# A change to a kernel

A Trainium2 kernel in raw Bass. Each change is traced through the code before it is run; then its result is given, and at the end why.

## The inputs

From the reference program:

~~~python
kernel_name = 'mk_decoder_preln_d1_seqx_r4_4d487b'
~~~

The reference program's inputs, by name, type and shape:

~~~text
x: float32 [8, 256, 256]
ctx_1024: float32 [8, 256, 256]
itok_SxS2_0_2016: int32 [256, 256]
L0_attn_Wq: float32 [256, 256]
L0_attn_Wk: float32 [256, 256]
L0_attn_Wv: float32 [256, 256]
L0_attn_Wo: float32 [256, 256]
L0_attn_gw: float32 [1, 16]
L0_attn_sw: float32 [1, 16]
L0_xattn_igate_w: float32 [8, 768]
L0_xattn_igate_b: float32 [8]
L0_xattn_fgate_w: float32 [8, 768]
L0_xattn_fgate_b: float32 [8]
L0_xattn_rpe: float32 [2017, 256]
L0_xattn_ln_w: float32 [256]
L0_xattn_ln_b: float32 [256]
L0_ffn_rn_g: float32 [256]
L0_ffn_rn_b: float32 [256]
L0_ffn_router_w: float32 [8, 256]
L0_ffn_router_b: float32 [8]
L0_ffn_ln_g: float32 [8, 256]
L0_ffn_ln_b: float32 [8, 256]
L0_ffn_w1: float32 [8, 256, 1024]
L0_ffn_b1: float32 [8, 1024]
L0_ffn_w2: float32 [8, 1024, 256]
L0_ffn_b2: float32 [8, 256]
~~~

## The kernel

This version passes the check below. Parts that the changes do not touch are left out, as marked.

~~~python
from contextlib import ExitStack
import numpy as np
import concourse.bass as bass
from concourse import mybir
from concourse.bass import ds
F32 = mybir.dt.float32
I32 = mybir.dt.int32
ALU = mybir.AluOpType
ACT = mybir.ActivationFunctionType
AX = mybir.AxisListType.X
P = 128
B, S, D = 8, 256, 256
T = B * S // P
HA, DA = 16, 16
HX, DX = 8, 32
E, I = 8, 1024
KC = D // P
HC = HA // KC
XC = HX // KC
LN_EPS = 1e-5
MLSTM_EPS = 1e-6
C_ID, C_TRI, C_TRIREV, C_ONE, C_BLK = 0, 128, 256, 384, 512
# ... lines 23 to 25 left out
NT = 2 * B * S // P + E * (P - 1) // P
NBLK = 257
GRP = 8
NBUF = 86
NPT, LAG = 4, 3
NTURNED = 6
GG = 2
LEAD = 6
NMIX = P // GRP
U_W = 17536
NPETR, NSIDE, NSECOND, NLATE, NTAIL, NE1 = 6, 10, 8, 8, 4, 4
LATE = NPETR + NSIDE + NSECOND
NSPARE = LATE + NLATE + NTAIL + NE1
NKEPT, NAGAIN = 16, 8
NFULL = NBUF + NSPARE
NFIRST = NFULL + NKEPT
# ... lines 42 to 44 left out
PITCH = P + 1
KH_W = 2 * HX * B * PITCH
QP, NQP = 16, 3
QL = 16
# ... lines 49 to 81 left out
class Chain:
    def __init__(self, eng, sem, base=0):
        self.eng, self.sem, self.n, self.base = eng, sem, 0, base
    def __call__(self, ins):
        self.n += 1
        ins.then_inc(self.sem, 1)
        self.eng.wait_ge(self.sem, self.base + self.n)
def build(nc, x_d, ctx_d, ctxr_d, idx_d, cst_d, wqT_d, wkT_d, wvT_d, woT_d, wk_d, gw_d, sw_d, wg_d, gb_d,
          rpe_d, lnw_d, lnb_d, rng_d, rnb_d, rw_d, rb_d, lg_d, lb_d, w1_d, b1_d, w2_d, b2_d, out_d):
    ctx = ExitStack()
# ... lines 92 to 98 stand in the diff
                done_with.append(h)
            return h
        def prime(sp, *groups):
            for g in groups:
                for h in g:
                    sp.sem_inc(h, 1)
        def retire(sp):
            for h in done_with:
                sp.sem_clear(h)
        def sems(name, n=2):
            return [sem(f"{name}{k}") for k in range(n)]
        def sb(name, shape, dt=F32):
            return ctx.enter_context(nc.sbuf_tensor(name, shape, dt))
        cst = sb("cst", [P, C_W])
        ident = cst[:, C_ID:C_ID + P]
        tri = cst[:, C_TRI:C_TRI + P]
        trirev = cst[:, C_TRIREV:C_TRIREV + P]
        ones = cst[:, C_ONE:C_ONE + P]
        blkm = cst[:, C_BLK:C_BLK + P]
        hm16 = cst[:, C_HM16:C_HM16 + HC]
        hm32 = cst[:, C_HM32:C_HM32 + XC]
# ... lines 120 to 123 left out
        X = sb("X", [P, T, D])
        QT = sb("QT", [P, KC, B, S])
        G = sb("G", [P, NBUF * D])
        KH, RING = G[:, 0:64 * D], G[:, 64 * D:NBUF * D]
        E1 = sb("E1", [P, 1024])
        U = sb("U", [P, U_W])
        eps_ap = sb("eps", [P, 2])
        pad_v = sb("pad_v", [P, 8])
        PET = sb("PET", [P, NPT, 512])
        GT = sb("GT", [P, 2, 2, HX, B])
        hopi = sb("hopi", [P, NBLK], I32)
        EX = sb("EX", [P, 2, HX * B])
        AT = sb("AT", [P, 2, HX * B])
        pswide = ctx.enter_context(nc.psum_tensor("ps", [P, 8 * 512], F32))
        psum = [pswide[:, k * 512:(k + 1) * 512] for k in range(8)]
        slots = sb("slots", [P, 2 * T], I32)
# ... lines 140 to 154 left out
        def bank(k, *shape):
            n = int(np.prod(shape))
            a = psum[k][:, 0:n]
            if len(shape) == 1:
                return a
            names = [f"d{j}" for j in range(len(shape))]
            return a.rearrange(f"p ({' '.join(names)}) -> p {' '.join(names)}", **dict(zip(names, shape)))
# ... lines 162 to 190 left out
        cs.at = KH_W // 2
# ... lines 192 to 195 left out
        cl = Carve(U, KH_W)
        cl.at = SECOND_AT + NSECOND * D
# ... lines 198 to 203 left out
        turned = sem("turned")
        ld_lnb, x_fin, x_ld, x_st = sem("ld_lnb"), sem("x_fin"), sem("x_ld"), sem("x_st")
        kept_dram = nc.dram_tensor("tokens_kept", [NKEPT * P, D], F32).ap().rearrange("(t p) d -> p t d", p=P)
        ld_idx, ld_cst, ld_x, ld_xr = sem("ld_idx"), sem("ld_cst"), sem("ld_x"), sem("ld_xr")
        ld_wv, ld_wq, ld_wkT, ld_wo, zeros = sem("ld_wv"), sem("ld_wq"), sem("ld_wkT"), sem("ld_wo"), sem("zeros")
# ... lines 209 to 214 stand in the diff
            sem("cx_ld"), sem("xt_full"), sem("xt_r"), sem("ct_full"), sem("ct_r"), sem("qt_full"), sem("qt_r"))
        v_full, v_r, q_full, q_r, k_full, k_r, kk_full, kk_r = (
            sem("v_full"), sem("v_r"), sem("q_full"), sem("q_r"), sem("k_full"), sem("k_r"), sem("kk_full"), sem("kk_r"))
# ... lines 218 to 223 stand in the diff
        NRC, NRG = 4, 8
        def rows_of(n):
            if n < NPETR:
                return PET[:, :, :].rearrange("p a b -> p (a b)")[:, ce.at + n * D:ce.at + (n + 1) * D]
# ... lines 228 to 252 left out
        def gathered(n):
            g = n // GG
            late = range(LATE // GG, (LATE + NLATE) // GG)
# ... lines 256 to 259 left out
        def last_in(n):
            if n < NFIRST + NAGAIN:
                return LATE + n - NFIRST
            if n < NFIRST + NAGAIN + NBUF:
                return n - NFIRST - NAGAIN + NSPARE
            return NFIRST + NAGAIN + THIRD_AT + n - NFIRST - NAGAIN - NBUF
        def packed(v):
            return v.rearrange("p (a s) e -> p a (s e)", s=2).rearrange("p a (s e) -> p a s e", e=DA)[:, :, 0:4:3, :]
        def gather(pool, n):
            dst = rows_of(n)
            landed, earlier, _ = gathered(n)
            if n % GG == 0 and earlier:
                pool.wait_ge(landed, earlier)
            pool.indirect_dma_start(out=dst, out_offset=None, in_=rpe_d,
                                    in_offset=bass.IndirectOffsetOnAxis(ap=hopi[:, n:n + 1], axis=0)) \
                .then_inc(landed, 16)
# ... lines 276 to 581 left out
            def copy(out, src, full, n, done):
                act.wait_ge(full, n)
                nc.scalar.activation(out, src, ACT.Copy).then_inc(done, 1)
# ... lines 585 to 815 left out
        KHx = U[:, 0:KH_W].rearrange("p (a x n) -> p a x n", a=2, n=PITCH)
        QA = U[:, KH_W // 2:KH_W // 2 + NQP * QP * 128].rearrange("p (n j t h b) -> p n j t h b", n=NQP * QP, j=KC, t=2, h=XC)
        QB = [a.rearrange("p (n j h b) -> p n j h b", n=QL, j=KC, h=XC) for a in (E1[:, :], U[:, KH_W:KH_W + 1024])]
        R = HX * B
        r_t, r_l, r_F, r_a = [E1[0:R, k * S:(k + 1) * S] for k in range(4)]
        r_ml, r_M = U[0:R, KH_W:KH_W + S], U[0:R, KH_W + S:KH_W + 2 * S]
        r_rev, r_one = U[0:R, KH_W + 2 * S:KH_W + 2 * S + P], ones[0:R, 0:1].to_broadcast([R, S])
        m_dram = nc.dram_tensor("run_max", [R, S + P], F32).ap()[:, 0:S]
        q_v, q_a, side_cp = sem("q_v"), sem("q_a"), sem("side_cp")
        prod = sem("prod")
        pet_r, kh_cp = sems("pet_r"), sems("kh_cp")
        r_full, r_ch, r_ab, r_ln, r_am = sem("r_full"), sem("r_ch"), sem("r_ab"), sem("r_ln"), sem("r_am")
        ex_r, r_M_r, r_tt, r_dma, r_ach = sem("ex_r"), sem("r_M_r"), sem("r_tt"), sem("r_dma"), sem("r_ach")
        NPAIR = (NBLK + 1) // 2
        NGRP = (NBLK + GRP - 1) // GRP
        PIECES = [(0, 2 * QP)] + [(n, QP) for n in range(2 * QP, P, QP)]
        NPA = len(PIECES)
        PIECES += [(n, min(QL, NBLK - n)) for n in range(P, NBLK, QL)]
        FREE_FIRST = LATE // 2
        Q_CHAIN, Q_TURN, Q_FOUR = NSPARE // 2 + 1, NSPARE // 2 + 6, NSPARE // 2 + 16
        NAHEAD, TLEAD = LAG, 4
        def tiles(q):
            return range(2 * q, min(2 * q + 2, NBLK))
        def turn_bank(q):
            return q % 3 if q < Q_FOUR else q % 4
        PER_GRP = GRP // 2
        MARKS = sorted({*range(NTURNED - NPT), *range(PER_GRP - 1, NPAIR, PER_GRP), NPAIR - 1})
        def products_done(p):
            return MARKS.index(p) + 1
        def turn_copy(copy, wait, q):
            wait(turned, q + 1)
            if NPT <= q < NTURNED:
                wait(prod, products_done(q - NPT))
            w = len(tiles(q)) * KC * P
            copy(PET[:, q % NPT, 0:w], bank(turn_bank(q), 512)[:, 0:w]).then_inc(pet_r[q % 2], 1)
        def mixed(g):
            o = 512 * (4 + 2 * (g % 2))
            return pswide[:, o:o + 1024].rearrange("p (j t x n) -> p j t x n", j=KC, t=2, n=GRP)
        def mixed_out(g):
            return KHx[:, 0, :, g * GRP:(g + 1) * GRP].rearrange("p (j x) n -> p j x n", j=KC)
        def single(g):
            return bank(6 if g % 2 else 4 + g // 2 % 2, HX * B, GRP)
        def piece_start(k):
            return PIECES[k][0]
        def piece_of(n):
            return max(k for k in range(len(PIECES)) if piece_start(k) <= n)
        def query_sides(k, j):
            n0, w = PIECES[k]
            if k >= NPA:
                return [(QB[(k - NPA) % 2][:, 0:w, j], QT[:, j, :, n0 - 1:n0 + w - 1].rearrange("p b s -> p s b"))]
            out = QA[:, n0 % (NQP * QP):n0 % (NQP * QP) + w, j]
            low = QT[:, j, :, n0 - 1:n0 + w - 1] if n0 else QT[:, j, :, 0:w - 1]
            high = QT[:, j, :, S - 1 - n0:S - 1 - n0 - w:-1]
            sides = [(out[:, 0 if n0 else 1:w, 0], low.rearrange("p b s -> p s b")),
                     (out[:, :, 1], high.rearrange("p b s -> p s b"))]
            if n0 == 0:
                sides.append((out[:, 0:1, 0], QT[:, j, :, S - 1:S].rearrange("p b s -> p s b")))
            return sides
        def turn_pair(pe, q):
            n0 = 2 * q
# ... lines 876 to 883 left out
            for n in tiles(q):
                src = rows_of(n)
# ... lines 886 to 888 left out
        def query_free(wait, k):
            if k == 1:
                wait(turned, FREE_FIRST)
            elif k < NPA:
                wait(prod, products_done((piece_start(k) - (NQP - 1) * QP) // 2 - 1))
            elif k == NPA:
                wait(r_dma, 16)
                wait(r_tt, 2)
            elif k >= NPA + 2:
                wait(prod, products_done(piece_start(k - 1) // 2 - 1))
        def parts_at(q):
            first = {k: (piece_start(k) - QP) // 2 for k in range(2, NPA)} | {1: FREE_FIRST, NPA: P // 2 - 8, NPA + 1: P // 2 - 4}
            for k in range(1, len(PIECES)):
                start = first[k] if k in first else piece_start(k - 1) // 2 + LAG
                a_step = 2 if k == 1 else 1
                for part in range(a_step * (q - start), a_step * (q - start + 1)):
                    if 0 <= part < XC * (2 if k < NPA else 1):
                        yield k, part
# ... lines 907 to 911 left out
        kept = cp.at - (KC * E + 2 * KC + E)
# ... lines 913 to 917 left out
        assert co.at == 64 * D
        mk = [co(KC, S) for _ in range(2)]
        hs = [co(2, HX, NVX) for _ in range(2)]
# ... lines 921 to 927 stand in the diff
        sc_full, add_r, c_r, pv_full = sem("m_s_full"), sem("m_add_r"), sem("m_c_r"), sem("m_pv_full")
        hs_r, sq_r, var_r, inv_r, hn_r, w_r, x2_r = (
            sem("m_hs_r"), sem("m_sq_r"), sem("m_var_r"), sem("m_inv_r"), sem("m_hn_r"), sem("m_w_r"), sem("m_x2_r"))
        m_ch, m_ach, w_ch = sem("m_ch"), sem("m_ach"), sem("m_w_ch")
        NUNIT = KC * B
        w1_ld, w2_ld, f_st = sem("w1_ld"), sem("w2_ld"), sem("f_st")
        cw = Carve(U[:, KH_W:U_W], U_W - KH_W)
# ... lines 935 to 937 left out
        frs = [cw(2) for _ in range(B)]
        rwp, LG = cw(KC, E), cw(T, E)
        b1s, lgs, lbs = cw(E, I // P), cw(E, KC), cw(E, KC)
        rnbb = GT[:, :, :, :, :].rearrange("p a b c d -> p (a b c d)").rearrange("p (k n) -> p k n", k=KC)
# ... lines 942 to 947 stand in the diff
        w1s = KHf[:, :, :, :, 0:P]
        w2s = KH[:, 0:E * (I // P) * D].rearrange("p (e n d) -> p e n d", e=E, n=I // P)
        def load_w1(sp, e, k):
            sp.dma_start(w1s[:, k, :, e], w1_d[e, k * P:(k + 1) * P].rearrange("p (c n) -> p c n", n=P)).then_inc(w1_ld, 16)
# ... lines 952 to 954 left out
        def mlstm_sync(sp):
# ... lines 956 to 990 left out
            def tiles_dead(e):
                return min(NUNIT, ND + min(ND, -(-(e + 1) * (I // P) * D // (XC * (S + P)))))
# ... lines 993 to 998 stand in the diff
                    load_w1(sp, e, k)
# ... lines 1000 to 1002 left out
            sp.wait_ge(m_ld, 16 * 5)
# ... lines 1004 to 1010 stand in the diff
                d = Dm[u % ND]
                for base, step, dst, src in ((1 - P, 1, d[:, :, S:S + P], d[:, :, P:S]), (0, -1, d[:, :, 0:P], d[:, :, 0:P])):
                    ins = nc.gpsimd.affine_select(dst, src, pattern=[[0, XC], [1, P]], compare_op=ALU.is_ge, fill=never,
                                                  base=base, channel_multiplier=step)
# ... lines 1015 to 1032 left out
            nc.gpsimd.tensor_scalar(lnwb, lnwb, 1.0, None, ALU.add).then_inc(w_one, 1)
            pool.wait_ge(w_one, 1)
            for u in range(3, NUNIT):
                mask(u)
# ... lines 1037 to 1042 stand in the diff
                pe.wait_ge(mx_ld[b % 2], 32 * (b // 2 + 1))
                if b >= 1:
# ... lines 1045 to 1139 left out
            turn_hidden(1)
            logits(0)
# ... lines 1142 to 1147 stand in the diff
                if b < B:
                    turn_hidden(b)
                logits(b - 1)
        def mlstm_scalar(act, at=None):
# ... lines 1152 to 1223 left out
            inv_std(B - 1)
            store_rows(0)
# ... lines 1226 to 1231 stand in the diff
                copy_turned(b)
                store_rows(b)
# ... lines 1234 to 1236 left out
        def mlstm_vector(dve):
            link = Chain(dve, m_ch)
            def add(u):
# ... lines 1240 to 1265 left out
            def scale(b):
# ... lines 1267 to 1339 left out
            mean_var(6)
# ... lines 1341 to 1346 stand in the diff
            hidden_rows(6)
            add_bias(3)
# ... lines 1349 to 1590 stand in the diff
                sp.dma_start(b2bc.rearrange("p e d -> p (e d)"), b2_d.rearrange("e d -> (e d)").partition_broadcast(P)) \
                    .then_inc(b2_ld, 16)
                sp.wait_ge(w1_ld, 16 * (3 + 2 * E))
                sp.wait_ge(w2_ld, 16 * E)
# ... lines 1595 to 1602 stand in the diff
                        .then_inc(z_ld[u], 16)
                pool.wait_ge(z_st, 16 * (B + 1))
                pool.wait_ge(tok_r, 1)
# ... lines 1606 to 1610 left out
                def step(n, u, i):
# ... lines 1612 to 1617 left out
                    pool.indirect_dma_start(out=out_d, out_offset=bass.IndirectOffsetOnAxis(ap=tok[:, u:u + 1], axis=0),
                                            in_=ysb[u], in_offset=None, bounds_check=B * S + P - 1, oob_is_err=True,
                                            compute_op=ALU.add).then_inc(scat, 16)
                    pool.wait_ge(scat, 16 * (n + 1))
# ... lines 1622 to 1629 stand in the diff
                pe.wait_ge(f_pk, 1)
                pe.matmul(bank(0, T * E), tri, picked.rearrange("p e t -> p (e t)"), start=True, stop=True)
                pe.matmul(bank(1, T * E), ones, picked.rearrange("p e t -> p (e t)"), start=True, stop=True).then_inc(f_ps, 1)
# ... lines 1633 to 1670 left out
                def step(n, u, i):
                    if live(n + 1):
                        up(n + 1, 1 - u, i + u)
                    if live(n + 2):
# ... lines 1675 to 1682 stand in the diff
                    e = act.value_load(tile_e[0:1, one(n)], min_val=0, max_val=E - 1)
                    act.wait_ge(U_full, done(n - 2))
                    nc.scalar.activation(w1c[u][:, 1], w1_of(e, 1), ACT.Copy) \
                        .then_inc(w1_a, 1)
# ... lines 1687 to 1691 left out
                def step(n, u, i):
                    act.wait_ge(U_full, done(n))
                    act.wait_ge(Y_full, done(n - 2))
                    for c in range(NI):
                        ins = nc.scalar.activation(gel[u][:, c, :], bank(1 + 2 * u + c // 4, 4, P)[:, c % 4], ACT.Gelu,
                                                   bias=b1c[u][:, c:c + 1])
                    ins.then_inc(gel_r, 1)
# ... lines 1699 to 1706 stand in the diff
                    return a.unsqueeze(2).to_broadcast([P, T, E])
                src = LG
                for k, m in enumerate((M1, M2)):
                    link(nc.vector.tensor_reduce(out=m, in_=src, op=ALU.max, axis=AX))
# ... lines 1711 to 1714 left out
                    if k == 0:
                        link(nc.vector.tensor_scalar(LG2, OH[0], -3.0e38, None, ALU.mult))
                        link(nc.vector.tensor_tensor(LG2, LG2, LG, ALU.add))
                        src = LG2
# ... lines 1719 to 1803 left out
                def step(n, u, i):
# ... lines 1805 to 1812 left out
                    dve.wait_ge(Y_full, done(n))
                    nc.vector.tensor_tensor(ysb[u], bank(7, 2, D)[:, u], b2bc[:, one(e), :].rearrange("p o n -> p (o n)"),
                                            ALU.add).then_inc(y_b, 1)
# ... lines 1816 to 1821 stand in the diff
    v = {k: np.asarray(a) for k, a in inputs.items()}
# ... lines 1823 to 1844 left out
~~~

## The check

Each version is built for the chip and then run in the instruction-level simulator with its race detector on. The run must end, and the outputs must be finite and agree with the reference within bounds. A version can fail by a data race, a semaphore race, a deadlock, NaN or inf, wrong values, a read of memory that it has not written, or a refusal by the build. The simulator fills memory that was never written with NaN and refuses most reads of bytes that still belong to an earlier tile.

## Change 1, to the kernel above

~~~diff
--- before.py
+++ after.py
@@ -92,7 +92,7 @@
     with ctx:
         early, late = ExitStack(), ExitStack()
         done_with = []
-        stage = [early]
+        stage = [late]
         def sem(name):
             h = stage[0].enter_context(nc.semaphore(name))
             if stage[0] is early:
@@ -209,6 +209,7 @@
         ld_wk, ld_s, ld_g = sem("ld_wk"), sem("ld_s"), sem("ld_g")
         w_ready, w_full = sem("w_ready"), sem("w_full")
         ch_v, ch_a = sem("ch_v"), sem("ch_a")
+        stage[0] = early
         mv_r, rstd_r, xn_r, mv2_r, rstd2_r, xn2_r = (
             sem("mv_r"), sem("rstd_r"), sem("xn_r"), sem("mv2_r"), sem("rstd2_r"), sem("xn2_r"))
         cx_ld, xt_full, xt_r, ct_full, ct_r, qt_full, qt_r = (
@@ -218,6 +219,7 @@
         eg_r, g_r, lg_r, cum_full, cl_r, gc_r, vp_r = (
             sem("eg_r"), sem("g_r"), sem("lg_r"), sem("cum_full"), sem("cl_r"), sem("gc_r"), sem("vp_r"))
         s_full, am_r, av_d, st_full, sm_r = sem("s_full"), sem("am_r"), sem("av_d"), sem("st_full"), sem("sm_r")
+        stage[0] = late
         lgx_r, gf_full, gct_r, att_r = sem("lgx_r"), sem("gf_full"), sem("gct_r"), sem("att_r")
         out_full, x1_r, gate_full, gate_r = sem("out_full"), sem("x1_r"), sem("gate_full"), sem("gate_r")
         NU = 4
@@ -921,7 +923,6 @@
         sq = co(2, HX, DX)
         hn = [co(2, HX, DX) for _ in range(2)]
         nrm, var, inv = [[co(2, HX) for _ in range(2)] for _ in range(3)]
-        stage[0] = late
         m_ld, w_one, v1_one = sem("m_ld"), sem("m_w_one"), sem("m_v1_one")
         mx_ld, keys_full, mk_r, cent_full, v1_r = sems("m_mx_ld"), sem("m_keys_full"), sem("m_mk_r"), sem("m_cent_full"), sem("m_v1_r")
         nm_ld, far_add, D_r = sems("m_nm_ld", ND), sem("m_far_add"), sem("m_D_r")
@@ -942,6 +943,7 @@
         zs = [a.rearrange("p (k s) -> p k s", k=KC) for a in (E1[:, 0:512], E1[:, 512:1024], co(512), co(512))]
         NZ, NRP = 4, 16
         f_w, f_rb, f_rs = sem("f_w"), sem("f_rb"), sem("f_rs")
+        fresh = sem("fresh")
         fst_r, fmv_r, frs_r, f_ln = sem("fst_r"), sem("fmv_r"), sem("frs_r"), sem("f_ln")
         hid_r, hT_full, hT_cp, lg_full, lg_cp, z_st = (
             sem("hid_r"), sem("hT_full"), sem("hT_cp"), sem("lg_full"), sem("lg_cp"), sem("z_st"))
@@ -993,6 +995,9 @@
             for e in range(3):
                 sp.wait_ge(pv_full, tiles_dead(e))
                 load_w2(sp, e)
+            retire(sp)
+            prime(sp, counters, counters)
+            sp.sem_inc(fresh, 1)
             for e in range(NUNIT // 2 - 2, E):
                 sp.wait_ge(add_r, 2 * e + 2)
                 for k in range(KC):
@@ -1004,7 +1009,6 @@
             sp.wait_ge(x2_r, B)
             sp.wait_ge(hT_cp, B)
             sp.wait_ge(lg_cp, B)
-            retire(sp)
         def mlstm_gpsimd(pool):
             def mask(u):
                 pool.wait_ge(nm_ld[u % ND], 16 * (u // ND + 1))
@@ -1037,6 +1041,7 @@
                 if u >= 5 and u % 2 == 1:
                     residual((u - 5) // 2)
             residual(B - 2)
+            pool.wait_ge(fresh, 1)
             residual(B - 1)
         def mlstm_tensor(pe, at=None):
             def keys(b):
@@ -1142,6 +1147,7 @@
             turn_hidden(2)
             logits(1)
             logits(2)
+            pe.wait_ge(fresh, 1)
             keep_going(1)
             turn_hidden(3)
             for b in range(4, B + 1):
@@ -1226,6 +1232,7 @@
             for b in range(1, 3):
                 copy_turned(b)
                 store_rows(b)
+            act.wait_ge(fresh, 1)
             for b in range(3, B - 1):
                 row_inv_std(b)
             for b in range(3, B):
@@ -1341,6 +1348,7 @@
             hidden_rows(3)
             hidden_rows(4)
             add_bias(2)
+            dve.wait_ge(fresh, 1)
             moments(7)
             hidden_rows(5)
             mean_var(7)
@@ -1349,242 +1357,58 @@
             hidden_rows(7)
             for b in range(4, B):
                 add_bias(b)
-        with nc.Block() as block:
-            @block.sync
-            def _(sp):
-                tokens_sync(sp)
-                sp.wait_ge(r_M_r, 1)
-                sp.dma_start(m_dram, r_M).then_inc(r_dma, 16)
-                sp.wait_ge(turned, (NFIRST - 1) // 2 + 1)
-                sp.dma_start(X[:, 0:NKEPT, :], kept_dram).then_inc(x_ld, 16)
-                sp.wait_ge(r_dma, 16)
-                mlstm_sync(sp)
-            @block.gpsimd
-            def _(pool):
-                rest = tokens_gpsimd(pool)
-                for i, n in enumerate(rest):
-                    evenly = NTURNED + 1 + i * (NPAIR - LEAD - NTURNED) // len(rest)
-                    if n < NFIRST:
-                        pool.wait_ge(x_st, 16 * ((n - NFULL) // 2 + 1))
-                        pool.wait_ge(turned, min(evenly, n // 2 - LEAD))
-                    else:
-                        pool.wait_ge(turned, max(last_in(n) // 2 + 1, min(evenly, n // 2 - LEAD)))
-                    gather(pool, n)
-                mlstm_gpsimd(pool)
-            @block.tensor
-            def _(pe):
-                tokens_tensor(pe)
-                def products(q):
-                    pe.wait_ge(pet_r[q % 2], q // 2 + 1)
-                    g = 2 * q // GRP
-                    if 2 * q % GRP == 0 and g >= 2:
-                        pe.wait_ge(kh_cp[g % 2], g // 2 - (1 if g >= NMIX + 2 and g % 2 == 0 else 0))
-                    pet = PET[:, q % NPT, :].rearrange("p (n j m) -> p n j m", n=2, j=KC)
-                    for n in tiles(q):
-                        k = piece_of(n)
-                        if n == piece_start(k):
-                            pe.wait_ge(q_v, k + 1)
-                            pe.wait_ge(q_a, k + 1)
-                        for j in range(KC):
-                            if n >= P:
-                                r = min(4, GRP - n % GRP)
-                                o = single(g)[:, j * XC * B:(j + 1) * XC * B, n % GRP:n % GRP + r].rearrange("p x n -> p n x")
-                                rhs = QB[(k - NPA) % 2][:, n - piece_start(k), j].rearrange("p h b -> p (h b)") \
-                                    .unsqueeze(1).to_broadcast([P, r, XC * B])
-                            else:
-                                r = min(2, GRP - n % GRP)
-                                o = mixed(g)[:, j, :, :, n % GRP:n % GRP + r].rearrange("p t x n -> p n t x")
-                                rhs = QA[:, n % (NQP * QP), j].rearrange("p t h b -> p t (h b)").unsqueeze(1) \
-                                    .to_broadcast([P, r, 2, XC * B])
-                            mm = pe.matmul(o, pet[:, n % 2, j, :], rhs, start=True, stop=True, skip_group_check=True)
-                    if q in MARKS:
-                        mm.then_inc(prod, 1)
-                products(0)
-                pe.wait_ge(gate_r, B)
-                for g in range(2):
-                    for c in range(2):
-                        mm = pe.transpose(bank(3, 2, 2, P)[0:R, g, c, :], GT[:, c, g].rearrange("p h b -> p (h b)"), ident)
-                mm.then_inc(r_full, 1)
-                for p in range(1, NTURNED - TLEAD):
-                    products(p)
-                for q in range(NTURNED, NPAIR + TLEAD):
-                    products(q - TLEAD)
-                    if q < NPAIR:
-                        turn_pair(pe, q)
-                    if q == NPAIR:
-                        mlstm_tensor(pe, "turned")
-                    if q == Q_TURN:
-                        pe.wait_ge(r_am, 1)
-                        o = bank(3, 4, R)
-                        pe.transpose(o[:, 0], r_a[:, 0:P], ident[0:R, 0:R])
-                        pe.transpose(o[:, 1], r_rev, ident[0:R, 0:R]).then_inc(r_tt, 1)
-                        pe.transpose(o[:, 2], r_ml[:, 0:P], ident[0:R, 0:R])
-                        pe.transpose(o[:, 3], r_ml[:, P:S], ident[0:R, 0:R]).then_inc(r_tt, 1)
-                mlstm_tensor(pe)
-            @block.scalar
-            def _(act):
-                tokens_scalar(act)
-                def query_part(k, part):
-                    if part == 0:
-                        query_free(act.wait_ge, k)
-                    sides = query_sides(k, 1)
-                    out, src = sides[part // XC]
-                    h = part % XC
-                    ins = nc.scalar.activation(out[:, :, h], src, ACT.Copy, scale=hm32[:, h:h + 1])
-                    if part == XC * len(sides) - 1:
-                        ins.then_inc(q_a, 1)
-                def copy(out, src):
-                    return nc.scalar.activation(out, src, ACT.Copy)
-                def log_sigmoid():
-                    act.wait_ge(r_full, 1)
-                    act.wait_ge(turned, NSPARE // 2)
-                    nc.scalar.activation(r_t, bank(3, 2, S)[0:R, 1, :], ACT.Abs).then_inc(r_ab, 1)
-                    act.wait_ge(r_ab, 1)
-                    nc.scalar.activation(r_l, r_t, ACT.Exp, scale=-1.0).then_inc(r_ach, 1)
-                    act.wait_ge(r_ach, 1)
-                    nc.scalar.activation(r_l, r_l, ACT.Ln, bias=ones[0:R, 0:1]).then_inc(r_ln, 1)
-                for q in range(NAHEAD, 4 * NGRP + LAG + 1):
-                    if q < NPAIR and q % 2 == 0:
-                        turn_copy(copy, act.wait_ge, q)
-                    if q == NSPARE // 2:
-                        log_sigmoid()
-                    for k, part in parts_at(q):
-                        query_part(k, part)
-                    if q == Q_TURN + 2:
-                        act.wait_ge(r_tt, 2)
-                        copy(AT[:, :, :], bank(3, 4, R)[:, 0:2])
-                        nc.scalar.activation(EX[:, :, :], bank(3, 4, R)[:, 2:4], ACT.Exp, scale=-1.0).then_inc(ex_r, 1)
-                    if q == NPAIR + 3:
-                        mlstm_scalar(act, "turned")
-                    if q == NPAIR + 5:
-                        mlstm_scalar(act, "masked")
-                    g = (q - 4 - LAG) // 4
-                    if g == NMIX + 1:
-                        g -= 1
-                    elif g == NMIX:
-                        continue
-                    if q >= 4 + LAG and (q - LAG) % 4 == 0 and g < NGRP:
-                        act.wait_ge(prod, products_done(min((g + 1) * GRP, NBLK + 1) // 2 - 1))
-                        if g == 0:
-                            act.wait_ge(x_fin, B)
-                            act.wait_ge(turned, (NPETR + NSIDE) // 2)
-                        if g < NMIX:
-                            copy(mixed_out(g), mixed(g)[:, :, 1]).then_inc(side_cp, 1)
-                        elif g % 2 == 0:
-                            if g == NMIX:
-                                act.wait_ge(turned, (NFIRST + NAGAIN) // 2)
-                                copy(KHx[:, 0, :, P:P + 1], single(g)[:, :, 0:1])
-                            w = min(GRP, NBLK - g * GRP)
-                            copy(KHx[:, 1, :, g * GRP - P:g * GRP - P + w], single(g)[:, :, 0:w]).then_inc(kh_cp[g % 2], 1)
-                mlstm_scalar(act)
-            @block.vector
-            def _(dve):
-                tokens_vector(dve)
-                def query_part(k, part):
-                    sides = query_sides(k, 0)
-                    if part == 0:
-                        query_free(dve.wait_ge, k)
-                    out, src = sides[part // XC]
-                    n = out.shape[1]
-                    half = (n + 1) // 2 if k == 0 or k >= NPA else n
-                    at = slice(0, half) if part % XC == 0 else slice(half, n)
-                    w = at.stop - at.start
-                    if part % 2 == 1 or w == 0:
-                        return
-                    ins = nc.vector.tensor_tensor(out[:, at], src[:, at].unsqueeze(2).to_broadcast([P, w, XC, B]),
-                                                  hm32.unsqueeze(1).unsqueeze(3).to_broadcast([P, w, XC, B]), ALU.mult)
-                    if part // XC == len(sides) - 1 and at.stop == n:
-                        ins.then_inc(q_v, 1)
-                def select(g):
-                    dve.wait_ge(side_cp, g + 1)
-                    for j in range(KC):
-                        w = 1 if g == 0 else 0
-                        n0 = g * GRP + w
-                        ins = nc.vector.copy_predicated(mixed_out(g)[:, j, :, w:GRP],
-                                                        tri.bitcast(I32)[:, n0 - 1:(g + 1) * GRP - 1].unsqueeze(1)
-                                                        .to_broadcast([P, XC * B, GRP - w]),
-                                                        mixed(g)[:, j, 0, :, w:GRP])
-                    ins.then_inc(kh_cp[g % 2], 1)
-                link = Chain(dve, r_ch)
-                ig, fg = bank(3, 2, S)[0:R, 0, :], bank(3, 2, S)[0:R, 1, :]
-                for q in range(NAHEAD, 4 * NGRP + LAG + 1):
-                    if q < NPAIR and q % 2 == 1:
-                        turn_copy(nc.vector.tensor_copy, dve.wait_ge, q)
-                    for k, part in parts_at(q):
-                        query_part(k, part)
-                    if q == Q_CHAIN:
-                        dve.wait_ge(r_full, 1)
-                        dve.wait_ge(r_ln, 1)
-                        link(nc.vector.scalar_tensor_tensor(r_t, fg, 0.0, r_l, ALU.min, ALU.subtract))
-                        link(nc.vector.tensor_tensor_scan(r_F, r_one, r_t, 0.0, ALU.mult, ALU.add))
-                        link(nc.vector.tensor_tensor(r_a, ig, r_F, ALU.subtract))
-                        nc.vector.tensor_tensor_scan(r_M, r_a, r_a, -3.0e38, ALU.max, ALU.max).then_inc(r_M_r, 1)
-                        dve.wait_ge(r_M_r, 1)
-                        nc.vector.tensor_tensor(r_ml, r_F, r_M, ALU.add)
-                        nc.vector.tensor_copy(r_rev, r_a[:, S - 1:P - 1:-1]).then_inc(r_am, 1)
-                    g = (q - 4 - LAG) // 4
-                    if q >= 4 + LAG and (q - LAG) % 4 == 0 and g < NGRP:
-                        if g < NMIX:
-                            select(g)
-                        elif g % 2 == 1:
-                            if g == NMIX + 1:
-                                dve.wait_ge(turned, (NFIRST + NAGAIN) // 2)
-                            dve.wait_ge(prod, products_done(min((g + 1) * GRP, NBLK + 1) // 2 - 1))
-                            nc.vector.tensor_copy(KHx[:, 1, :, g * GRP - P:(g + 1) * GRP - P], single(g)).then_inc(kh_cp[g % 2], 1)
-                mlstm_vector(dve)
         early.close()
-        cl = Carve(PET[:, :, :].rearrange("p a b -> p (a b)"), kept)
-        posh = QT[:, :, :, :].rearrange("p j b s -> p (j b s)").rearrange("p (k n) -> p k n", n=P)
-        open_, base = cw(NT, E), cw(E)
-        ntile, tile_end, tile_f, slot_f = cw(E), cw(E), cw(NT), cw(2 * T)
-        b1c = [cw(I // P) for _ in range(2)]
-        fill_f, tok_f, wgt = cw(NT), cw(NT), cw(NT)
-        LG2, EQ = cl(T, E), cl(T, E)
-        OH = [cl(T, E) for _ in range(2)]
-        picked, upto, slot_of = cl(E, T), cl(E, T), cl(E, T)
-        over = LG2.rearrange("p t e -> p (t e)").rearrange("p (e t) -> p e t", e=E)
-        M1, M2, IX, PR = cl(T), cl(T), cl(T), cl(T)
-        pair_w, pos, first_of = cl(2 * T), cl(2 * T), cl(2 * T)
-        pool_pad = cw(8)
-        f_ch, f_df, f_ex, f_pk, f_ps = sem("f_ch"), sem("f_df"), sem("f_ex"), sem("f_pk"), sem("f_ps")
-        in_tile, wts_r, pos_r, filled_full, tok_r = (
-            sem("in_tile"), sem("wts_r"), sem("pos_r"), sem("filled_full"), sem("tok_r"))
-        b2_ld = sem("b2_ld")
-        f_ov, f_so, f_hit = sem("f_ov"), sem("f_so"), sem("f_hit")
-        NI = I // P
-        cg = Carve(RING, 22 * D)
-        z_in = [cg(D) for _ in range(2)]
-        hT = [cg(KC, P) for _ in range(2)]
-        gel = [cg(NI, P) for _ in range(2)]
-        ysb = [cg(D) for _ in range(2)]
-        b2bc = cg(E, D)
-        NPL = 3
-        load = RING[:, 0:NPL * 2 * T * NT].rearrange("p (a k n) -> p a k n", a=NPL, n=NT)
-        w1c = [QT[:, u].rearrange("p b s -> p (b s)").rearrange("p (k c n) -> p k c n", k=KC, n=P) for u in range(2)]
-        tok, tokg = slots[:, 0:2], slots[:, 2:4]
-        Z_full, h_r, w1_v, w1_a, U_full, gel_r, Y_full, y_r, put, tokg_r = counters = [
-            sem(n) for n in ("Z_full", "h_r", "w1_v", "w1_a", "U_full", "gel_r", "Y_full", "y_r", "put", "tokg_r")]
-        z_ld, y_b, scat = sems("z_ld"), sem("y_b"), sem("scat")
-        NPOS = 8
-        def done(m):
-            return m + 3
-        def each_tile(eng, step, ahead=0):
-            pairs = (NT - 3) // 2
-            with eng.Fori(0, pairs) as i:
-                for u in range(2):
-                    step(2 * i + u, u, i)
-            for n in range(2 * pairs, NT):
-                step(n, n % 2, n // 2)
-        def live(n):
-            return not isinstance(n, int) or n < NT
-        def one(n):
-            return ds(n, 1)
-        def w1_of(e, k):
-            return w1s[:, k, :, one(e)].rearrange("p c o n -> p c (o n)")
-        with nc.Block() as block:
-            @block.sync
-            def _(sp):
-                prime(sp, counters, counters)
+        def experts():
+            cl = Carve(PET[:, :, :].rearrange("p a b -> p (a b)"), kept)
+            posh = QT[:, :, :, :].rearrange("p j b s -> p (j b s)").rearrange("p (k n) -> p k n", n=P)
+            open_, base = cw(NT, E), cw(E)
+            ntile, tile_end, tile_f, slot_f = cw(E), cw(E), cw(NT), cw(2 * T)
+            b1c = [cw(I // P) for _ in range(2)]
+            fill_f, tok_f, wgt = cw(NT), cw(NT), cw(NT)
+            LG2, EQ = cl(T, E), cl(T, E)
+            OH = [cl(T, E) for _ in range(2)]
+            picked, upto, slot_of = cl(E, T), cl(E, T), cl(E, T)
+            over = LG2.rearrange("p t e -> p (t e)").rearrange("p (e t) -> p e t", e=E)
+            M1, M2, IX, PR = cl(T), cl(T), cl(T), cl(T)
+            pair_w, pos, first_of = cl(2 * T), cl(2 * T), cl(2 * T)
+            pool_pad = cw(8)
+            f_ch, f_df, f_ex, f_pk, f_ps = sem("f_ch"), sem("f_df"), sem("f_ex"), sem("f_pk"), sem("f_ps")
+            in_tile, wts_r, pos_r, filled_full, tok_r = (
+                sem("in_tile"), sem("wts_r"), sem("pos_r"), sem("filled_full"), sem("tok_r"))
+            b2_ld = sem("b2_ld")
+            f_ov, f_so, f_hit = sem("f_ov"), sem("f_so"), sem("f_hit")
+            NI = I // P
+            cg = Carve(RING, 22 * D)
+            z_in = [cg(D) for _ in range(2)]
+            hT = [cg(KC, P) for _ in range(2)]
+            gel = [cg(NI, P) for _ in range(2)]
+            ysb = [cg(D) for _ in range(2)]
+            b2bc = cg(E, D)
+            NPL = 3
+            load = RING[:, 0:NPL * 2 * T * NT].rearrange("p (a k n) -> p a k n", a=NPL, n=NT)
+            w1c = [QT[:, u].rearrange("p b s -> p (b s)").rearrange("p (k c n) -> p k c n", k=KC, n=P) for u in range(2)]
+            tok, tokg = slots[:, 0:2], slots[:, 2:4]
+            Z_full, h_r, w1_v, w1_a, U_full, gel_r, Y_full, y_r, put, tokg_r = counters = [
+                sem(n) for n in ("Z_full", "h_r", "w1_v", "w1_a", "U_full", "gel_r", "Y_full", "y_r", "put", "tokg_r")]
+            z_ld, y_b, scat = sems("z_ld"), sem("y_b"), sem("scat")
+            NPOS = 8
+            def done(m):
+                return m + 3
+            def each_tile(eng, step, ahead=0):
+                pairs = (NT - 3) // 2
+                with eng.Fori(0, pairs) as i:
+                    for u in range(2):
+                        step(2 * i + u, u, i)
+                for n in range(2 * pairs, NT):
+                    step(n, n % 2, n // 2)
+            def live(n):
+                return not isinstance(n, int) or n < NT
+            def one(n):
+                return ds(n, 1)
+            def w1_of(e, k):
+                return w1s[:, k, :, one(e)].rearrange("p c o n -> p c (o n)")
+            def experts_sync(sp):
+                sp.wait_ge(z_st, 16 * (B + 1))
                 sp.dma_start(out_d[0:B * S].rearrange("(t p) d -> p t d", p=P), X[:, :, :]).then_inc(f_st, 16)
                 sp.dma_start(out_d[B * S:B * S + P], X[:, 0]).then_inc(f_st, 16)
                 sp.wait_ge(Z_full, done(1))
@@ -1595,8 +1419,7 @@
                 sp.wait_ge(b2_ld, 16)
                 sp.wait_ge(f_st, 32)
                 sp.wait_ge(scat, 16 * NT)
-            @block.gpsimd
-            def _(pool):
+            def experts_gpsimd(pool):
                 def fetch(u):
                     pool.indirect_dma_start(out=z_in[u], out_offset=None, in_=z_dram,
                                             in_offset=bass.IndirectOffsetOnAxis(ap=tokg[:, u:u + 1], axis=0)) \
@@ -1622,8 +1445,7 @@
                     nc.gpsimd.tensor_tensor(pool_pad[:, 2 * u + 1:2 * u + 2], ones[:, 0:1], ones[:, 1:2], ALU.mult) \
                         .then_inc(put, 1)
                 each_tile(pool, step)
-            @block.tensor
-            def _(pe):
+            def experts_tensor(pe):
                 def keep_going(n):
                     for _ in range(n):
                         pe.matmul(bank(3, 512), ident, X[:, 0:2, :].rearrange("p t d -> p (t d)"), start=True, stop=True)
@@ -1675,8 +1497,7 @@
                         turn_z(n + 2, u, i + 1)
                     down(n, u, i)
                 each_tile(pe, step)
-            @block.scalar
-            def _(act):
+            def experts_scalar(act):
                 act.wait_ge(f_df, 1)
                 nc.scalar.activation(M2, M2, ACT.Exp).then_inc(f_ex, 1)
                 def weights(n, u, i):
@@ -1699,8 +1520,8 @@
                     if live(n + 2):
                         weights(n + 2, u, i + 1)
                 each_tile(act, step)
-            @block.vector
-            def _(dve):
+            def experts_vector(dve):
+                dve.wait_ge(lg_cp, B)
                 link = Chain(dve, f_ch)
                 iota = cst[:, C_IOTA:C_IOTA + E].unsqueeze(1).to_broadcast([P, T, E])
                 def wide(a):
@@ -1816,6 +1637,196 @@
                     dve.wait_ge(y_b, n + 1)
                     nc.vector.tensor_scalar(ysb[u], ysb[u], wgt[:, one(n)], None, ALU.mult).then_inc(y_r, 1)
                 each_tile(dve, step)
+            return counters, (experts_sync, experts_gpsimd, experts_tensor, experts_scalar, experts_vector)
+        counters, (experts_sync, experts_gpsimd, experts_tensor, experts_scalar, experts_vector) = experts()
+        with nc.Block() as block:
+            @block.sync
+            def _(sp):
+                tokens_sync(sp)
+                sp.wait_ge(r_M_r, 1)
+                sp.dma_start(m_dram, r_M).then_inc(r_dma, 16)
+                sp.wait_ge(turned, (NFIRST - 1) // 2 + 1)
+                sp.dma_start(X[:, 0:NKEPT, :], kept_dram).then_inc(x_ld, 16)
+                sp.wait_ge(r_dma, 16)
+                mlstm_sync(sp)
+                experts_sync(sp)
+            @block.gpsimd
+            def _(pool):
+                rest = tokens_gpsimd(pool)
+                for i, n in enumerate(rest):
+                    evenly = NTURNED + 1 + i * (NPAIR - LEAD - NTURNED) // len(rest)
+                    if n < NFIRST:
+                        pool.wait_ge(x_st, 16 * ((n - NFULL) // 2 + 1))
+                        pool.wait_ge(turned, min(evenly, n // 2 - LEAD))
+                    else:
+                        pool.wait_ge(turned, max(last_in(n) // 2 + 1, min(evenly, n // 2 - LEAD)))
+                    gather(pool, n)
+                mlstm_gpsimd(pool)
+                experts_gpsimd(pool)
+            @block.tensor
+            def _(pe):
+                tokens_tensor(pe)
+                def products(q):
+                    pe.wait_ge(pet_r[q % 2], q // 2 + 1)
+                    g = 2 * q // GRP
+                    if 2 * q % GRP == 0 and g >= 2:
+                        pe.wait_ge(kh_cp[g % 2], g // 2 - (1 if g >= NMIX + 2 and g % 2 == 0 else 0))
+                    pet = PET[:, q % NPT, :].rearrange("p (n j m) -> p n j m", n=2, j=KC)
+                    for n in tiles(q):
+                        k = piece_of(n)
+                        if n == piece_start(k):
+                            pe.wait_ge(q_v, k + 1)
+                            pe.wait_ge(q_a, k + 1)
+                        for j in range(KC):
+                            if n >= P:
+                                r = min(4, GRP - n % GRP)
+                                o = single(g)[:, j * XC * B:(j + 1) * XC * B, n % GRP:n % GRP + r].rearrange("p x n -> p n x")
+                                rhs = QB[(k - NPA) % 2][:, n - piece_start(k), j].rearrange("p h b -> p (h b)") \
+                                    .unsqueeze(1).to_broadcast([P, r, XC * B])
+                            else:
+                                r = min(2, GRP - n % GRP)
+                                o = mixed(g)[:, j, :, :, n % GRP:n % GRP + r].rearrange("p t x n -> p n t x")
+                                rhs = QA[:, n % (NQP * QP), j].rearrange("p t h b -> p t (h b)").unsqueeze(1) \
+                                    .to_broadcast([P, r, 2, XC * B])
+                            mm = pe.matmul(o, pet[:, n % 2, j, :], rhs, start=True, stop=True, skip_group_check=True)
+                    if q in MARKS:
+                        mm.then_inc(prod, 1)
+                products(0)
+                pe.wait_ge(gate_r, B)
+                for g in range(2):
+                    for c in range(2):
+                        mm = pe.transpose(bank(3, 2, 2, P)[0:R, g, c, :], GT[:, c, g].rearrange("p h b -> p (h b)"), ident)
+                mm.then_inc(r_full, 1)
+                for p in range(1, NTURNED - TLEAD):
+                    products(p)
+                for q in range(NTURNED, NPAIR + TLEAD):
+                    products(q - TLEAD)
+                    if q < NPAIR:
+                        turn_pair(pe, q)
+                    if q == NPAIR:
+                        mlstm_tensor(pe, "turned")
+                    if q == Q_TURN:
+                        pe.wait_ge(r_am, 1)
+                        o = bank(3, 4, R)
+                        pe.transpose(o[:, 0], r_a[:, 0:P], ident[0:R, 0:R])
+                        pe.transpose(o[:, 1], r_rev, ident[0:R, 0:R]).then_inc(r_tt, 1)
+                        pe.transpose(o[:, 2], r_ml[:, 0:P], ident[0:R, 0:R])
+                        pe.transpose(o[:, 3], r_ml[:, P:S], ident[0:R, 0:R]).then_inc(r_tt, 1)
+                mlstm_tensor(pe)
+                experts_tensor(pe)
+            @block.scalar
+            def _(act):
+                tokens_scalar(act)
+                def query_part(k, part):
+                    if part == 0:
+                        query_free(act.wait_ge, k)
+                    sides = query_sides(k, 1)
+                    out, src = sides[part // XC]
+                    h = part % XC
+                    ins = nc.scalar.activation(out[:, :, h], src, ACT.Copy, scale=hm32[:, h:h + 1])
+                    if part == XC * len(sides) - 1:
+                        ins.then_inc(q_a, 1)
+                def copy(out, src):
+                    return nc.scalar.activation(out, src, ACT.Copy)
+                def log_sigmoid():
+                    act.wait_ge(r_full, 1)
+                    act.wait_ge(turned, NSPARE // 2)
+                    nc.scalar.activation(r_t, bank(3, 2, S)[0:R, 1, :], ACT.Abs).then_inc(r_ab, 1)
+                    act.wait_ge(r_ab, 1)
+                    nc.scalar.activation(r_l, r_t, ACT.Exp, scale=-1.0).then_inc(r_ach, 1)
+                    act.wait_ge(r_ach, 1)
+                    nc.scalar.activation(r_l, r_l, ACT.Ln, bias=ones[0:R, 0:1]).then_inc(r_ln, 1)
+                for q in range(NAHEAD, 4 * NGRP + LAG + 1):
+                    if q < NPAIR and q % 2 == 0:
+                        turn_copy(copy, act.wait_ge, q)
+                    if q == NSPARE // 2:
+                        log_sigmoid()
+                    for k, part in parts_at(q):
+                        query_part(k, part)
+                    if q == Q_TURN + 2:
+                        act.wait_ge(r_tt, 2)
+                        copy(AT[:, :, :], bank(3, 4, R)[:, 0:2])
+                        nc.scalar.activation(EX[:, :, :], bank(3, 4, R)[:, 2:4], ACT.Exp, scale=-1.0).then_inc(ex_r, 1)
+                    if q == NPAIR + 3:
+                        mlstm_scalar(act, "turned")
+                    if q == NPAIR + 5:
+                        mlstm_scalar(act, "masked")
+                    g = (q - 4 - LAG) // 4
+                    if g == NMIX + 1:
+                        g -= 1
+                    elif g == NMIX:
+                        continue
+                    if q >= 4 + LAG and (q - LAG) % 4 == 0 and g < NGRP:
+                        act.wait_ge(prod, products_done(min((g + 1) * GRP, NBLK + 1) // 2 - 1))
+                        if g == 0:
+                            act.wait_ge(x_fin, B)
+                            act.wait_ge(turned, (NPETR + NSIDE) // 2)
+                        if g < NMIX:
+                            copy(mixed_out(g), mixed(g)[:, :, 1]).then_inc(side_cp, 1)
+                        elif g % 2 == 0:
+                            if g == NMIX:
+                                act.wait_ge(turned, (NFIRST + NAGAIN) // 2)
+                                copy(KHx[:, 0, :, P:P + 1], single(g)[:, :, 0:1])
+                            w = min(GRP, NBLK - g * GRP)
+                            copy(KHx[:, 1, :, g * GRP - P:g * GRP - P + w], single(g)[:, :, 0:w]).then_inc(kh_cp[g % 2], 1)
+                mlstm_scalar(act)
+                experts_scalar(act)
+            @block.vector
+            def _(dve):
+                tokens_vector(dve)
+                def query_part(k, part):
+                    sides = query_sides(k, 0)
+                    if part == 0:
+                        query_free(dve.wait_ge, k)
+                    out, src = sides[part // XC]
+                    n = out.shape[1]
+                    half = (n + 1) // 2 if k == 0 or k >= NPA else n
+                    at = slice(0, half) if part % XC == 0 else slice(half, n)
+                    w = at.stop - at.start
+                    if part % 2 == 1 or w == 0:
+                        return
+                    ins = nc.vector.tensor_tensor(out[:, at], src[:, at].unsqueeze(2).to_broadcast([P, w, XC, B]),
+                                                  hm32.unsqueeze(1).unsqueeze(3).to_broadcast([P, w, XC, B]), ALU.mult)
+                    if part // XC == len(sides) - 1 and at.stop == n:
+                        ins.then_inc(q_v, 1)
+                def select(g):
+                    dve.wait_ge(side_cp, g + 1)
+                    for j in range(KC):
+                        w = 1 if g == 0 else 0
+                        n0 = g * GRP + w
+                        ins = nc.vector.copy_predicated(mixed_out(g)[:, j, :, w:GRP],
+                                                        tri.bitcast(I32)[:, n0 - 1:(g + 1) * GRP - 1].unsqueeze(1)
+                                                        .to_broadcast([P, XC * B, GRP - w]),
+                                                        mixed(g)[:, j, 0, :, w:GRP])
+                    ins.then_inc(kh_cp[g % 2], 1)
+                link = Chain(dve, r_ch)
+                ig, fg = bank(3, 2, S)[0:R, 0, :], bank(3, 2, S)[0:R, 1, :]
+                for q in range(NAHEAD, 4 * NGRP + LAG + 1):
+                    if q < NPAIR and q % 2 == 1:
+                        turn_copy(nc.vector.tensor_copy, dve.wait_ge, q)
+                    for k, part in parts_at(q):
+                        query_part(k, part)
+                    if q == Q_CHAIN:
+                        dve.wait_ge(r_full, 1)
+                        dve.wait_ge(r_ln, 1)
+                        link(nc.vector.scalar_tensor_tensor(r_t, fg, 0.0, r_l, ALU.min, ALU.subtract))
+                        link(nc.vector.tensor_tensor_scan(r_F, r_one, r_t, 0.0, ALU.mult, ALU.add))
+                        link(nc.vector.tensor_tensor(r_a, ig, r_F, ALU.subtract))
+                        nc.vector.tensor_tensor_scan(r_M, r_a, r_a, -3.0e38, ALU.max, ALU.max).then_inc(r_M_r, 1)
+                        dve.wait_ge(r_M_r, 1)
+                        nc.vector.tensor_tensor(r_ml, r_F, r_M, ALU.add)
+                        nc.vector.tensor_copy(r_rev, r_a[:, S - 1:P - 1:-1]).then_inc(r_am, 1)
+                    g = (q - 4 - LAG) // 4
+                    if q >= 4 + LAG and (q - LAG) % 4 == 0 and g < NGRP:
+                        if g < NMIX:
+                            select(g)
+                        elif g % 2 == 1:
+                            if g == NMIX + 1:
+                                dve.wait_ge(turned, (NFIRST + NAGAIN) // 2)
+                            dve.wait_ge(prod, products_done(min((g + 1) * GRP, NBLK + 1) // 2 - 1))
+                            nc.vector.tensor_copy(KHx[:, 1, :, g * GRP - P:(g + 1) * GRP - P], single(g)).then_inc(kh_cp[g % 2], 1)
+                mlstm_vector(dve)
+                experts_vector(dve)
 def kernel(**inputs):
     import concourse.bacc as bacc
     from concourse.bass_utils import run_bass_kernel_spmd
~~~

### Trace

1. The diff in order.
 - `stage = [early]` becomes `[late]`. `stage[0] = early` now stands before `mv_r`, and `stage[0] = late` after `sm_r`. The old switch before `m_ld` goes. This decides which semaphores are recycled.
 - New semaphore `fresh`.
 - `mlstm_sync`: `retire(sp)`, `prime(sp, counters, counters)` and `sem_inc(fresh, 1)` come after the three `load_w2` waits. The final `retire` goes.
 - One `wait_ge(fresh, 1)` each on pool, PE, act and dve.
 - The first `nc.Block()` moves below. The second block's setup and bodies become `experts()`, which returns five functions.
 - `experts_sync` gains `sp.wait_ge(z_st, 16 * (B + 1))` and loses the prime. `experts_vector` gains `dve.wait_ge(lg_cp, B)`.
 - The single block calls tokens, mlstm and experts in turn, so the barrier between the two blocks is gone.

2. Semaphore supply. The early names are 6 (`mv_r` on), 7 (`cx_ld` on), 8 (`v_full` on), 7 (`eg_r` on) and 5 (`s_full` on): 33. `experts()` opens 5 + 5 + 1 + 3 + 10 + 4 = 28 (`z_ld` is two). Since 28 < 33, the live number after `early.close()` is below the number before it. That earlier peak grows by one, `fresh`, against the 256 on the core, of which some are reserved. The full count cannot be formed from the printed lines.

3. Python scope. `mlstm_sync` uses `counters`, which the inner function binds locally. `counters, (...) = experts()` binds it in `build` before the block calls `mlstm_sync`, so the closure finds it. The functions `experts_*` see `cw`, `kept`, `X` and `LG` from `build`. Nothing printed assigns an outer name inside `experts()` that code outside needs, other than the returned ones. The name resolution closes.

4. Could a cleared semaphore still be in use? The 33 are the token-stage names. The relative-position loop uses `turned`, `prod`, `pet_r`, `q_v`, `q_a`, `gate_r` and `r_*`, all late now. Before the clear SP waits `pv_full` at `tiles_dead(2)`: 3·8·256 = 6144 over 4·384 = 1536 gives 4, so the threshold is min(16, ND + min(ND, 4)). That count comes from PE after value matmuls, which need pool's masks, dve's adds and act's work, each behind that engine's `tokens_*` call in program order. Every early wait therefore lies before the clear, as far as the printed lines show. Whether an omitted mlstm line names an early semaphore cannot be seen.

5. Could a recycled semaphore be touched before the clear? SP runs clear, then two increments per counter, then `fresh`, in its own order. Each of the other four engines waits `fresh` inside its mlstm part, before its `experts_*` call. `Chain(dve, f_ch)` starts from 0. Counters start at 2, so `done(-2)` = 1 is met at once, `done(0)` = 3 needs one real increment, and `done(38)` = 41 needs 39 with NT = 32 + 7 = 39. These values match the old prime.

6. Can `fresh` hang? SP needs `pv_full` only up to the threshold above. PE waits `fresh` after `logits(2)`, act after `store_rows(2)`, dve after `add_bias(2)`, pool after `residual(B - 2)`. `logits(2)` needs hidden rows of batch 2, which are late in mlstm. All value matmuls up to the threshold concern earlier units and do not lie behind the new waits. Afterwards SP waits `add_r` 14 and 16, whose adds are not seen behind the wait. The SP waits for `x2_r`, `hT_cp` and `lg_cp` at 8 come after `fresh` has been raised. No cycle appears.

7. What did the barrier order? SP first: its DMA of `X` to `out_d` follows `x2_r` at B, so the rows are final. Act first waits `f_df` and PE first waits `f_pk`, both from dve's routing. Pool waits `z_st` at 144 and `tok_r` before it fetches into `z_in`. So only dve can begin early, and `lg_cp` at 8 stands in front.

8. What can dve overwrite there? `LG2`, `EQ` and others start at the first column of PET and end by `kept`, which leaves out 16 + 4 + 8 = 28 columns of `cp`. The size suggests router tables, but the lines that fill it are left out. Reads of such tables end no later than the eighth logits copy. `load` takes 3·32·39 = 3744 of RING's 5632 columns and covers `mk`, `hs`, `sq`, `hn` and perhaps `zs`. PE's reads of turned rows in `zs` end before `lg_full`, hence before `lg_cp`; act's `copy_turned(7)` precedes `hT_cp` and the logits. The bytes dve itself used are earlier on its own queue, with the engine-side waits that the omitted lines carry.

9. Does a DMA still read such a buffer? Act's `store_rows(3..7)` runs until `z_st` = 144, and dve is not shown waiting on `z_st`. The DMA skill page says that only the full completion count shows a DMA has finished. If the source of `store_rows` lies under `posh`, `load` or the PET tables, dve could write it too soon. The source and the first writer of `posh` are in omitted lines. `zs` is split as k by s, the turned layout for the logits, so it is not evidently the row source. The question stays open without a printed conflict.

10. PSUM: PE's `bank(0)` and `bank(1)` writes follow `f_pk`, and so dve's `lg_cp` wait and everything act copied for the logits. `keep_going`'s bank 3 writes come on PE after the same point. The Trainium skill's PSUM page makes same-bank access by two engines an error, and the chain act to PE to `lg_cp` to dve to `f_pk` keeps them apart.

11. Weights and b2: SP's wait on `w1_ld` stood in the second block already, near its end, so consumers must have had their own waits without the barrier. `b2bc` is loaded after `Z_full` at `done(1)` = 4, past the routing that uses `load`. This part is unaffected.

12. Forecast. The semaphore recycling closes through `pv_full`, `fresh` and 28 of 33. The riskiest new access is dve's routing writes without the barrier; `dve.wait_ge(lg_cp, B)` closes them for PE and act, while the store DMAs are the remaining doubt. A pass is expected; a data race is the likeliest failure.

Verdict before the run: it passes the check (chance of passing: 66 in 100).

### Result

The version passed the check. It also gave the right result on a Trainium2 chip.

## Why change 1 passed

A near version failed with a data race:

~~~text
RaceCondition: Single-core race (core 0)
READ(U) without proper synchronization with prior op WRITE(U) which is DVE instruction #619, but this READ is only synchronized with DVE instructions through #618.
Prior Instruction I-7564 : DVE TensorTensor wait:S[lg_full]>=7 out=[dt.float32@U_set+16768:[[17536, 128], [1, 16]]] in=[dt.float32@ps_set+3584:[[4096, 128], [128, 2], [1, 8]], dt.float32@PET_set+1332:[[2048, 128], [0, 2], [1, 8]]] op=AluOpType.add  update:S[lg_cp]++1
[cut]
~~~

From that version to this one:

~~~diff
--- before.py
+++ after.py
@@ -1042,4 +1042,5 @@
                     residual((u - 5) // 2)
             residual(B - 2)
+            pool.wait_ge(fresh, 1)
             residual(B - 1)
         def mlstm_tensor(pe, at=None):
@@ -1147,4 +1148,5 @@
             logits(1)
             logits(2)
+            pe.wait_ge(fresh, 1)
             keep_going(1)
             turn_hidden(3)
@@ -1231,4 +1233,5 @@
                 copy_turned(b)
                 store_rows(b)
+            act.wait_ge(fresh, 1)
             for b in range(3, B - 1):
                 row_inv_std(b)
@@ -1346,4 +1349,5 @@
             hidden_rows(4)
             add_bias(2)
+            dve.wait_ge(fresh, 1)
             moments(7)
             hidden_rows(5)
@@ -1417,5 +1421,4 @@
                 sp.wait_ge(scat, 16 * NT)
             def experts_gpsimd(pool):
-                pool.wait_ge(fresh, 1)
                 def fetch(u):
                     pool.indirect_dma_start(out=z_in[u], out_offset=None, in_=z_dram,
@@ -1444,5 +1447,4 @@
                 each_tile(pool, step)
             def experts_tensor(pe):
-                pe.wait_ge(fresh, 1)
                 def keep_going(n):
                     for _ in range(n):
@@ -1497,5 +1499,4 @@
                 each_tile(pe, step)
             def experts_scalar(act):
-                act.wait_ge(fresh, 1)
                 act.wait_ge(f_df, 1)
                 nc.scalar.activation(M2, M2, ACT.Exp).then_inc(f_ex, 1)
@@ -1521,5 +1522,5 @@
                 each_tile(act, step)
             def experts_vector(dve):
-                dve.wait_ge(fresh, 1)
+                dve.wait_ge(lg_cp, B)
                 link = Chain(dve, f_ch)
                 iota = cst[:, C_IOTA:C_IOTA + E].unsqueeze(1).to_broadcast([P, T, E])
~~~

The riskiest place is where the barrier between the two blocks disappears: `experts_vector` reads the router logits `LG` through `tensor_reduce`, straight after `mlstm_vector` on the same engine has written them with `add_bias`. The rule, from the Trainium skill's VectorE page, is that the pipeline drain after an op does not make a same-engine read-after-write safe; a semaphore wait can. The line that supplies it is `dve.wait_ge(lg_cp, B)`: eight `add_bias` calls each raise `lg_cp`, so 8 means all of `LG` has landed.

The near version had `dve.wait_ge(fresh, 1)` there instead. `fresh` comes from SP and says nothing about the late adds. Its message names the write: a DVE add waiting `lg_full` at 7, into 16 columns of `U` at 16768, updating `lg_cp`. That is tile pair 6 of `LG`. The reading instruction is cut off; likely it is that `tensor_reduce`, with the DVE writes known finished only through #618.

In the kernel before the change the block boundary, with SP's `sp.wait_ge(lg_cp, B)` before it, protected this read. The recycled counters hold because SP clears, primes and raises `fresh` in order, and each other engine waits on it before its expert code. The near version's message does not bear on moving those `fresh` waits earlier.

The trace in hindsight. The forecast was right. Steps 7, 8 and 12 decided it by naming `lg_cp` at 8 as the guard for the early vector work. The reason given was incomplete: step 12 credits the line "for PE and act", whereas the near version shows that it also orders the vector engine's own `LG` writes before its own reads, which no step examines. The end of step 8 comes nearest: for the bytes that the vector engine itself used it leans on their being earlier on its own queue and on waits in omitted lines, and the near version shows that for the last `LG` writes neither is enough. Step 8 speaks of overwriting and not of reading `LG`, so it is weak there rather than false. The counts 33, 28, 39, 41, 3744 and the threshold term 4 recount correctly. Steps 4, 8, 9 and 11 rested partly on left-out lines or inference. The clean run settles step 9's doubt about the row stores for the simulator, and the right chip result shows no harm in that run; step 2's semaphore supply is settled by the build.

To carry over. When two blocks are merged and their barrier goes, check each engine's first reads against its own last writes too, since on VectorE program order alone does not cover a read-after-write and a wait or an explicit drain must.
